# A change to a kernel

A Trainium2 kernel in raw Bass for eight cores. Each change is traced through the code before it is run; then its result is given, and at the end why.

## The inputs

From the reference program:

~~~python
kernel_name = 'mk_prb_d2_jaxref_r8_d1d3a8'
~~~

The reference program's inputs, by name, type and shape, before any split over the cores:

~~~text
L0_attn_x: float32 [4, 1024, 128]
L0_attn_WQ: float32 [128, 128]
L0_attn_WK: float32 [128, 128]
L0_attn_WO: float32 [128, 128]
L0_attn_Winv: float32 [128, 128]
L0_attn_U_b: float32 [128, 64]
L0_attn_V_b: float32 [128, 64]
L0_attn_W_b: float32 [128, 64]
L0_attn_bias_b: float32 [128]
L0_attn_U_t: float32 [128, 64]
L0_attn_V_t: float32 [128, 64]
L0_attn_W_t: float32 [128, 64]
L0_attn_X_t: float32 [128, 64]
L0_attn_bias_t: float32 [128]
L0_attn_alpha_bi: float32 []
L0_attn_alpha_tri: float32 []
L0_ffn_W1: float32 [8, 128, 512]
L0_ffn_b1: float32 [8, 512]
L0_ffn_W2: float32 [8, 256, 128]
L0_ffn_b2: float32 [8, 128]
L0_ffn_Wr: float32 [128, 8]
L0_ffn_br: float32 [8]
L1_attn_c_attn_w: float32 [128, 384]
L1_attn_c_attn_b: float32 [384]
L1_attn_c_proj_w: float32 [128, 128]
L1_attn_c_proj_b: float32 [128]
L1_ffn_w_freq_real: float32 [128, 128]
L1_ffn_w_freq_imag: float32 [128, 128]
L1_ffn_bias: float32 [128]
~~~

## The kernel

This version passes the check below. Parts that the changes do not touch are left out, as marked.

~~~python
from contextlib import ExitStack
import numpy as np
import concourse.bass as bass
from concourse import mybir
F32 = mybir.dt.float32
F32R = mybir.dt.float32r
ALU = mybir.AluOpType
ACT = mybir.ActivationFunctionType
AX = mybir.AxisListType
B, T, D, R = 4, 1024, 128, 64
E, HF = 8, 256
NH, HD = 16, 8
ST = 4
MASK = -10000.0
FAR = -1.0e38
EPS = 1e-5
N_CORES = 8
HALVES = N_CORES // B
P = 128
OWN = T // HALVES
NO = OWN // P
NG = OWN // ST
NTL = NO + 1
TOK = NTL * P
NX = NO + ST
CHUNKS = ((0, 3), (3, 5))
R_AT = (3, 2)
WARM = (10, 0)
LN2_AT = 5
QK_AT = E - 1
X2B = (6, 3)
SCALE = float(np.float32(1) / np.sqrt(np.float32(HD)))
LN1 = (slice(0, 3), slice(3, NX))
KW = 2 * NG + P
HG = 4
GH = NH // HG
KQ = 3 * HD
KM = KQ + 2
PARTS = ("local", "own", "other")
EARLY = dict(ident=P, Wr=E, br=E, desc=E, flag=1, nflag=1, otherm=1, low=2)
# ... lines 41 to 43 left out
def columns(pack):
    at, out = 0, {}
    for name, n in pack.items():
        out[name] = slice(at, at + n)
        at += n
    return out, at
class Chain:
    def __init__(self, eng, sem):
        self.eng, self.sem, self.n = eng, sem, 0
    def __call__(self, ins):
        self.n += 1
        ins.then_inc(self.sem, 1)
        self.eng.wait_ge(self.sem, self.n)
PAIRS = NO // 2
UNITS = HG * PAIRS
PW = 2 * P
SETS = 2 * len(PARTS)
MID = CHUNKS[0][1] * P
PIECES = [[("Q", 0, MID), ("K", 0, MID), ("K", MID, TOK), ("Q", MID, OWN)],
          [("Q", 0, MID), ("K", 0, MID), ("K", MID, TOK), ("Q", MID, OWN)]] + \
         [[("K", 0, OWN), ("K", OWN, TOK), ("Q", 0, OWN)]] * (HG - 2)
KZ = 3
MISC = "VYKMTU"
MB = 6
LEAD_MB = (6, 7, 6, 7, 4, 5, 6, 7, 4, 5, 4, 7, 6, 5)
AB = ((0, 1), (2, 3))
SB = (4, 5)
END_SB = (1, 3, 4, 5)
OB = 7
V_SLOTS = (((2, 5),), ((5, 6), (0, 2)))
EARLY_STEPS = [("K", 0, 0), ("K", 0, 1)]
GAP_STEPS = [("Y", 0, 0), ("V", 0, 0), ("K", 1, 0)]
# ... lines 76 to 99 left out
STEPS = late_steps()
ALL_STEPS = EARLY_STEPS + GAP_STEPS + STEPS
PIECE = {step[1:]: n for n, step in enumerate(s for s in ALL_STEPS if s[0] == "K")}
DVE_PIECE = PIECE[0, 2]
def fill_banks():
    steps = sum(kind in MISC for kind, _, _ in ALL_STEPS)
    order = LEAD_MB + (MB,) * (steps - len(LEAD_MB))
    return [(b, order[:n].count(b)) for n, b in enumerate(order)]
def score_bank(n):
    k = n - UNITS * SETS + 2 * len(END_SB)
    if k < 0:
        return SB[n % len(SB)], n - len(SB)
    return END_SB[k % len(END_SB)], n - len(END_SB) if k >= len(END_SB) - len(SB) else None
FILLS = fill_banks()
FILLS_OF = {b: sum(f[0] == b for f in FILLS) for b in (4, 5, 6, 7)}
SLOTS = 4
class Walk:
    def __init__(self):
        self.before = dict.fromkeys("VKANMSPOTYUF", 0)
    def run(self, do, steps):
        for step in steps:
            do(self, *step)
            self.before[step[0]] += 1
    def fills(self):
        return sum(self.before[k] for k in MISC)
    def misc(self):
        return FILLS[self.fills()][0]
    def of_bank(self):
        return FILLS[self.fills()][1]
    def piece(self):
        return self.before["K"]
def build(nc, a, out):
    with ExitStack() as ctx:
        def sb(name, shape, dt=F32):
            return ctx.enter_context(nc.sbuf_tensor(name, shape, dt))
        def sem(name):
            return ctx.enter_context(nc.semaphore(name))
        banks = ctx.enter_context(nc.psum_tensor("banks", [P, 8, 512], F32))
        bank = [banks[:, i, :] for i in range(8)]
        (early_at, early_n), (pack0_at, pack0_n), (pack1_at, pack1_n) = columns(EARLY), columns(PACK0), columns(PACK1)
        x = sb("x_tok", [P, NX, D])
# ... lines 141 to 143 left out
        e_ = {k: early[:, v] for k, v in early_at.items()}
        w = {k: pack0[:, v] for k, v in pack0_at.items()}
        w1 = {k: pack1[:, v] for k, v in pack1_at.items()}
        ident = e_["ident"]
# ... lines 148 to 150 left out
        xst, gsum = sb("xst", [P, NX, D]), sb("gsum", [P, 3, D])
        ones = sb("ones", [P, 512])
        xnT, z, zs = sb("xnT", [P, TOK]), sb("z", [P, TOK]), sb("zs", [P, TOK])
        carry = sb("carry", [P, 2])
        xh, xl = sb("xh", [P, TOK], F32R), sb("xl", [P, TOK], F32R)
        W1s = sb("W1s", [P, 2 * E, 2 * HF], F32R)
        KE = GH * TOK // (2 * HF)
        W1h, W1l = ([W1s[:, (k * KE + e) if e < KE else 2 * KE + k * (E - KE) + e - KE, :] for e in range(E)]
                    for k in range(2))
        LQ, LK, UB, UTb = sb("LQ", [P, 3 * R]), sb("LK", [P, 4 * R]), sb("UB", [P, D]), sb("UTb", [R + E + 1, D])
# ... lines 161 to 163 left out
        CW = max(hi - lo for lo, hi in CHUNKS) * P
# ... lines 165 to 199 left out
        expert_in = [sem(f"expert_in{e}") for e in range(E)]
        g_chain, d_chain = sem("g_chain"), sem("d_chain")
        g_const, mask_ready = sem("g_const"), sem("mask_ready")
        var_ready, root_ready = sem("var_ready"), sem("root_ready")
        ln_ready, xn_ready, xno_ready, gsum_ready = sem("ln_ready"), sem("xn_ready"), sem("xno_ready"), sem("gsum_ready")
        xT_ps, gT_ps, xT_ready, xl_ready = sem("xT_ps"), sem("gT_ps"), sem("xT_ready"), sem("xl_ready")
        scan_ready, z_ready = sem("scan_ready"), sem("z_ready")
        set1_ps, set1_sb, set2_ps, set2_sb = sem("set1_ps"), sem("set1_sb"), sem("set2_ps"), sem("set2_sb")
        bb_ready, g_ps, g_sb = sem("bb_ready"), sem("g_ps"), sem("g_sb")
        lg_ps, dif_ready, tanh_ready, w9_ready = sem("lg_ps"), sem("dif_ready"), sem("tanh_ready"), sem("w9_ready")
        w9_ps, w9T_ready, lg_used = sem("w9_ps"), sem("w9T_ready"), sem("lg_used")
        r_ps, r_act, r_dve = sem("r_ps"), sem("r_act"), sem("r_dve")
        w1h_ready, w1l_ready, w1l1_ready = sem("w1h_ready"), sem("w1l_ready"), sem("w1l1_ready")
        h_ps, sil_ready, h_used = sem("h_ps"), sem("sil_ready"), sem("h_used")
        y_ps, y_used = sem("y_ps"), sem("y_used")
        xn2_ready, xn2_ps, xn2T_ready, xn2l_ready = sem("xn2_ready"), sem("xn2_ps"), sem("xn2T_ready"), sem("xn2l_ready")
        wreph_ready, wrepl_ready, identr_ready = sem("wreph_ready"), sem("wrepl_ready"), sem("identr_ready")
# ... lines 217 to 227 left out
        def sub(c, t):
            return slice((t - CHUNKS[c][0]) * P, (t - CHUNKS[c][0] + 1) * P)
        def converted(piece):
            if piece == DVE_PIECE:
                return k0_ready, GH
            return qk_ready, piece + (piece < DVE_PIECE)
        def values_of(tile, h):
            lo = (tile * NH + h) * (HD + 1)
            return vall[:, lo:lo + 32]
        def pair(p):
            return slice(p * PW, (p + 1) * PW)
        def misc_full(eng, wk):
            eng.wait_ge(m_ps, wk.fills() + 1)
# ... lines 241 to 248 left out
            def layer1(wk, kind, g, i):
                if kind == "K" and wk.piece() == (PIECE[0, 1] if g == 0 else max(
                        PIECE[g, m] for m, v in enumerate(PIECES[g]) if v[0] == "K")):
                    sp.wait_ge(*converted(wk.piece()))
                    if g >= KZ:
                        sp.wait_ge(s_ps, (g - KZ + 1) * PAIRS * SETS)
                    n = TOK if g else PIECES[0][1][2]
                    for r in range(GH):
                        rows = slice(32 * r, 32 * r + 32)
                        sp.dma_start(kz[g % KZ][rows, r, 0:n].bitcast(F32),
                                     ks[rows, g % 2, 0:n].bitcast(F32)).then_inc(k_rows[g], 16)
# ... lines 260 to 269 left out
        def _(act):
            S = nc.scalar
# ... lines 272 to 276 left out
            def xn2_out(c):
                act.wait_ge(xn2_ps, c + 1)
                S.activation(xn2h[:, cols[c]], bank[X2B[c]][:, 0:width[c]], ACT.Copy).then_inc(xn2h_ready, 1)
            def xn2T_out(c):
                act.wait_ge(xn2l_ready, c + 1)
                S.activation(xn2T[:, cols[c]], bank[X2B[c]][:, 0:width[c]], ACT.Copy).then_inc(xn2T_ready, 1)
            def high(e):
                act.wait_ge(expert_in[e], 16)
                S.activation(W1h[e], experts[:, e, 0:2 * HF], ACT.Copy).then_inc(w1h_ready, 1)
            def xT_out(c):
                act.wait_ge(xl_ready, c + 1)
                S.activation(xnT[:, cols[c]], bank[6 + c][:, 0:width[c]], ACT.Copy).then_inc(xT_ready, 1)
            def xh_out(c):
                act.wait_ge(xT_ps, c + 1)
                S.activation(xh[:, cols[c]], bank[6 + c][:, 0:width[c]], ACT.Copy).then_inc(xh_ready, 1)
            def layer1(wk, kind, g, i):
                if kind == "K":
# ... lines 294 to 307 left out
                    S.activation(hp[piece % SLOTS][:, 0:n], o, ACT.Identity, scale=(lowq[:, :], e_["low"][:, 1:2])[k],
                                 bias=bl[:, k, g:g + 1]).then_inc(hp_ready if piece == DVE_PIECE else m_used[wk.misc()], 1)
                elif kind == "V":
                    misc_full(act, wk)
# ... lines 312 to 318 left out
                elif kind == "S":
# ... lines 320 to 323 left out
                    S.activation(pT[:, n % 8, :], bank[score_bank(n)[0]], ACT.Exp,
                                 bias=e_["otherm"] if PARTS[i // 2] == "other" else 0.0).then_inc(p_ready, 1)
                elif kind == "O":
                    act.wait_ge(p_used, len(PARTS) * (g + 1))
# ... lines 328 to 349 left out
            def others():
                act.wait_ge(ln_ready, 2)
                for t in range(NTL, NX):
                    S.activation(xst[:, t, :], x[:, t, :], ACT.Identity, scale=ln[:, 5, t:t + 1],
                                 bias=ln[:, 6, t:t + 1]).then_inc(xno_ready, 1)
                act.wait_ge(early_in, 16)
                S.activation(identr[:, :], ident, ACT.Copy).then_inc(identr_ready, 1)
            def folded():
                act.wait_ge(set2_ps, 1)
                S.activation(LQ[:, :], bank[6][:, 0:3 * R], ACT.Copy)
                S.activation(LK[:, 0:3 * R], bank[6][:, 3 * R:6 * R], ACT.Copy)
                S.activation(LK[:, 3 * R:4 * R], w["xt"], ACT.Copy)
                S.activation(UB[:, :], bank[6][:, 6 * R:6 * R + D], ACT.Identity, scale=w["al_rows"])
                S.activation(UT, bank[7][0:R, 0:D], ACT.Identity, scale=w["al_tri"][0:R, :])
                S.activation(b2a[0:1, :], bank[7][0:1, D:2 * D], ACT.Copy).then_inc(set2_sb, 1)
            def half_difference():
                act.wait_ge(dif_ready, 1)
                S.activation(gs[:, 3, :], gs[:, 2, :], ACT.Tanh, scale=0.5).then_inc(tanh_ready, 1)
            def routing_out():
                act.wait_ge(small_in, 2 * 16)
                act.wait_ge(w9_ps, 1)
                S.activation(w9T[:, 0:512], bank[6][R:R + E + 1, :], ACT.Copy)
                S.activation(w9T[:, 512:TOK], bank[6][R + 32:R + 32 + E + 1, 0:P], ACT.Copy).then_inc(w9T_ready, 1)
            for c in range(2):
                n = width[c]
                for e in range(E):
# ... lines 376 to 391 left out
                    if e == R_AT[c]:
                        act.wait_ge(r_ps, c * 5 + 1)
                        if c:
                            act.wait_ge(r_dve, 1)
                        S.activation(sa[:, 0:n], bank[6][:, 0:n], ACT.Copy).then_inc(r_act, 1)
                    if e == R_AT[c] + 1:
                        act.wait_ge(r_ps, c * 5 + 3)
                        S.activation(sc[:, 0:n], bank[6][0:R, 0:n], ACT.Copy).then_inc(r_act, 1)
                        if c == 0:
# ... lines 401 to 405 left out
                    if c == 0 and e == E - 1:
# ... lines 407 to 410 left out
                        S.activation(mloc_r[:, :], mloc[:, :], ACT.Copy).then_inc(identr_ready, 1)
                        S.activation(lowq[:, :], e_["low"][:, 0:1], ACT.Copy, scale=SCALE)
                        S.activation(bl[:, 1, :], w1["bqk"][:, HG:2 * HG], ACT.Identity, scale=e_["low"][:, 1:2])
                        S.activation(bqs[:, :], w1["bqk"][:, 0:HG], ACT.Copy, scale=SCALE).then_inc(identr_ready, 1)
                        act.wait_ge(identr_ready, 3)
                        S.activation(bl[:, 0, :], bqs[:, :], ACT.Identity, scale=e_["low"][:, 0:1]).then_inc(identr_ready, 1)
                    if c == 0 and e == 6:
                        act.wait_ge(g_ps, 1)
                        S.activation(aT[:, :, :], bank[7][:, 0:2 * D].rearrange("p (k n) -> p k n", k=2), ACT.Copy,
                                     scale=1.0 / D).then_inc(g_sb, 1)
                    if c == 1 and e == 0:
                        act.wait_ge(g_ps, 2)
                        S.activation(G[:, :], bank[7][:, 2 * D:3 * D], ACT.Copy).then_inc(g_sb, 1)
                    if c == 1 and e == LN2_AT:
                        xn2_out(0)
                    if c == 1 and e == LN2_AT + 1:
                        xn2T_out(0)
                    if c == 1 and e == QK_AT:
                        wk.run(layer1, EARLY_STEPS)
            S.activation(ln[:, 4, 0:1], ones[:, 0:1], ACT.Exp)
            wk.run(layer1, GAP_STEPS)
            xn2_out(1)
# ... lines 433 to 435 left out
        def _(pool):
            G_ = nc.gpsimd
# ... lines 438 to 443 left out
            def root(t, turn):
                pool.wait_ge(var_ready, turn)
                G_.tensor_tensor(ln[:, 2, t], ln[:, 1, t], power[:, t], ALU.pow).then_inc(root_ready, 1)
            def low(e):
                pool.wait_ge(w1h_ready, e + 1)
                G_.tensor_tensor(W1l[e], experts[:, e, 0:2 * HF], W1h[e].bitcast(F32),
                                 ALU.subtract).then_inc(w1l_ready, 1)
            root(LN1[0], 1)
            low(0)
            root(LN1[1], 2)
            pool.wait_ge(xn_ready, 2)
            pool.wait_ge(xno_ready, ST - 1)
            G_.tensor_tensor(gsum[:, 0, :], xst[:, NO, :], xst[:, NO + 1, :], ALU.add)
            link(G_.tensor_tensor(gsum[:, 1, :], xst[:, NO + 2, :], xst[:, NO + 3, :], ALU.add))
            G_.tensor_tensor(gsum[:, 2, :], gsum[:, 0, :], gsum[:, 1, :], ALU.add).then_inc(gsum_ready, 1)
            low(2)
            low(3)
            pool.wait_ge(rcount_in, 16)
            pool.wait_ge(scan_ready, 1)
            G_.tensor_tensor(z[:, 0:OWN], zs[:, 0:OWN], rcount[:, 0:OWN], ALU.mult).then_inc(z_ready, 1)
            for e in range(4, E):
                low(e)
            def masks_transposed():
                G_.memset(mstr[:, :], 0.0)
                link(G_.memset(mloc[:, :], 0.0))
                G_.affine_select(out=mstr[:, :], in_=mstr[:, :], compare_op=ALU.is_ge, fill=MASK,
                                 base=-(ST - 1), pattern=[[1, OWN]], channel_multiplier=-ST)
                link(G_.affine_select(out=mloc[:, :], in_=mloc[:, :], compare_op=ALU.is_ge, fill=MASK,
                                      base=0, pattern=[[1, P]], channel_multiplier=-1))
                for lo, other in ((0, 64), (64, 0)):
                    last = G_.memset(mloc[lo:lo + 64, other:other + 64], FAR)
                link(last)
                pool.sem_inc(mask_ready, 1)
            def clear():
                G_.memset(nm[:, :, :, :, :].bitcast(F32), 0.0)
                G_.memset(vall[:, (2 + NO) * NH * (HD + 1):], 0.0)
                G_.memset(vaug[:, :, :, HD:HD + 1], 1.0).then_inc(mask_ready, 1)
            def masks_clear():
                link(G_.memset(mask1[:, :, :], 0.0))
            def masks_global():
                G_.affine_select(out=mask1[:, :, 0:NG], in_=mask1[:, :, 0:NG], compare_op=ALU.is_ge, fill=MASK,
                                 base=-(ST - 1), pattern=[[P, NO], [-ST, NG]], channel_multiplier=1)
                pool.wait_ge(early_in, 16)
                G_.tensor_tensor(mask1[:, :, NG:2 * NG], ones[:, 0:NO * NG].rearrange("p (t k) -> p t k", t=NO),
                                 e_["otherm"].unsqueeze(2).broadcast_to([P, NO, NG]), ALU.mult)
            def masks_local():
                link(G_.affine_select(out=mask1[:, :, 2 * NG:KW], in_=mask1[:, :, 2 * NG:KW], compare_op=ALU.is_ge,
                                      fill=MASK, base=0, pattern=[[0, NO], [-1, P]], channel_multiplier=1))
                for lo, other in ((0, 64), (64, 0)):
                    last = G_.memset(mask1[lo:lo + 64, :, 2 * NG + other:2 * NG + other + 64], FAR)
                link(last)
                pool.sem_inc(mask_ready, 1)
            def weights_low():
                pool.wait_ge(wreph_ready, 1)
                G_.tensor_tensor(wrepl[:, :, :, :], wrep, wreph[:, :, :, :].bitcast(F32),
                                 ALU.subtract).then_inc(wrepl_ready, 1)
# ... lines 500 to 506 left out
            def layer1(wk, kind, g, i):
                if kind == "K" and wk.piece() != DVE_PIECE:
                    side, lo, hi = PIECES[g][i]
                    piece, n = wk.piece(), hi - lo
                    halves = kt[piece % SLOTS][:, 0:n], hp[piece % SLOTS][:, 0:n]
                    pool.wait_ge(m_used[wk.misc()], wk.of_bank() + 1)
                    if g >= 2 and side == "K":
                        pool.wait_ge(k_rows[g - 2], 16 * GH)
                    dst = qs[:, g, lo:hi] if side == "Q" else ks[:, g % 2, lo:hi]
                    G_.tensor_tensor(dst, halves[0], halves[1].bitcast(F32), ALU.subtract).then_inc(qk_ready, 1)
# ... lines 517 to 525 left out
        def _(dve):
            link = Chain(dve, d_chain)
            V = nc.vector
            def variance(t):
                even, odd = stats[:, t, 1], stats[:, t, 4]
                mean, var, s0, s1 = (ln[:, k, t] for k in (0, 1, 3, 4))
                V.tensor_tensor(s0, even, odd, ALU.add)
                V.tensor_tensor(s1, even, odd, ALU.subtract)
                link(V.tensor_tensor(var, stats[:, t, 2], stats[:, t, 5], ALU.add))
                V.tensor_scalar(mean, s0, 0.5, None, ALU.mult)
                V.tensor_scalar(var, var, 1.0 / D, EPS, ALU.mult, ALU.add)
                link(V.tensor_tensor(s1, s1, s1, ALU.mult))
                V.scalar_tensor_tensor(out=var, in0=s1, scalar=0.25, in1=var, op0=ALU.mult,
                                       op1=ALU.add).then_inc(var_ready, 1)
            def inverse_sd(t, turn):
                mean, var, r, s0, rstd, nmr = (ln[:, k, t] for k in (0, 1, 2, 3, 5, 6))
                dve.wait_ge(root_ready, turn)
                link(V.tensor_tensor(s0, r, r, ALU.mult))
                link(V.scalar_tensor_tensor(out=s0, in0=s0, scalar=-0.5, in1=var, op0=ALU.mult, op1=ALU.mult))
                link(V.scalar_tensor_tensor(out=rstd, in0=s0, scalar=1.5, in1=r, op0=ALU.add, op1=ALU.mult))
                if turn == 2:
                    link(V.scalar_tensor_tensor(out=nmr, in0=mean, scalar=-1.0, in1=rstd, op0=ALU.mult, op1=ALU.mult))
            def normalise(dst, t):
                return V.tensor_scalar(dst[:, t, :], x[:, t, :], ln[:, 0, t:t + 1], ln[:, 5, t:t + 1],
                                       ALU.subtract, ALU.mult)
            def statistics(lo, hi):
                for t in range(lo, hi):
                    last = V.bn_stats(stats[:, t, :], x[:, t, :])
                return last
            def normalise1(c):
                inverse_sd(LN1[c], c + 1)
                dve.sem_inc(ln_ready, 1)
                for t in range(*CHUNKS[c]):
                    last = normalise(xst, t)
                last.then_inc(xn_ready, 1)
            def x_low(c):
                dve.wait_ge(xh_ready, c + 1)
                V.tensor_tensor(xl[:, cols[c]], bank[6 + c][:, 0:width[c]], xh[:, cols[c]].bitcast(F32),
                                ALU.subtract).then_inc(xl_ready, 1)
# ... lines 565 to 576 left out
            def best_one():
                dve.wait_ge(lg_ps, 2)
                dve.wait_ge(early_in, 16)
                link(V.tensor_tensor(lg[:, :, :], bank[5][:, 3 * D:3 * D + NTL * E].rearrange("p (t e) -> p t e", t=NTL),
                                     e_["br"].unsqueeze(1).broadcast_to(wide), ALU.add))
                dve.sem_inc(lg_used, 1)
                top(lg[:, :, :], gt[:, 0, :, :], gs[:, 0, :], gs[:, 3, :])
            def second_best():
                link(V.scalar_tensor_tensor(out=gt[:, 1, :, :], in0=gt[:, 0, :, :], scalar=-3.0e38, in1=lg[:, :, :],
                                            op0=ALU.mult, op1=ALU.add))
                top(gt[:, 1, :, :], gt[:, 2, :, :], gs[:, 1, :], gs[:, 3, :])
                V.tensor_tensor(gs[:, 2, :], gs[:, 1, :], gs[:, 0, :], ALU.subtract).then_inc(dif_ready, 1)
            wide = [P, NTL, E]
            def top(logits, hot, best, tmp):
                link(V.tensor_reduce(best, logits, AX.X, ALU.max))
                link(V.tensor_tensor(hot, logits, best.unsqueeze(2).broadcast_to(wide), ALU.is_equal))
                link(V.tensor_tensor(hot, hot, e_["desc"].unsqueeze(1).broadcast_to(wide), ALU.mult))
                link(V.tensor_reduce(tmp, hot, AX.X, ALU.max))
                link(V.tensor_tensor(hot, hot, tmp.unsqueeze(2).broadcast_to(wide), ALU.is_equal))
            def running_sums():
                dve.wait_ge(gT_ps, 1)
                dve.wait_ge(g_const, 1)
                link(V.tensor_tensor_scan(zs[:, OWN:TOK], ones[:, 0:NG], bank[5][:, 0:P], 0.0, ALU.mult, ALU.add))
                link(V.tensor_tensor(carry[:, 0:1], zs[:, TOK - 1:TOK], e_["flag"], ALU.mult))
                V.tensor_tensor_scan(zs[:, 0:OWN], ones[:, 0:OWN], xnT[:, 0:OWN], carry[:, 0:1],
                                     ALU.mult, ALU.add).then_inc(scan_ready, 1)
                dve.wait_ge(scan_ready, 1)
                link(V.tensor_tensor(carry[:, 1:2], zs[:, OWN - 1:OWN], e_["nflag"], ALU.mult))
                dve.wait_ge(rcount_in, 16)
                V.scalar_tensor_tensor(out=z[:, OWN:TOK], in0=zs[:, OWN:TOK], scalar=carry[:, 1:2],
                                       in1=rcount[:, OWN:TOK], op0=ALU.add, op1=ALU.mult).then_inc(z_ready, 1)
            def routing():
                dve.wait_ge(tanh_ready, 1)
                V.tensor_scalar(gs[:, 0, :], gs[:, 3, :], -0.5, 0.5, ALU.mult, ALU.add)
                link(V.tensor_scalar(gs[:, 1, :], gs[:, 3, :], 0.5, 0.5, ALU.mult, ALU.add))
                V.tensor_tensor(gt[:, 0, :, :], gt[:, 0, :, :], gs[:, 0, :].unsqueeze(2).broadcast_to(wide), ALU.mult)
                link(V.tensor_tensor(gt[:, 2, :, :], gt[:, 2, :, :], gs[:, 1, :].unsqueeze(2).broadcast_to(wide), ALU.mult))
                V.tensor_tensor(w9[:, :, 1:E + 1], gt[:, 0, :, :], gt[:, 2, :, :], ALU.add).then_inc(w9_ready, 1)
            def statistics2(c, lo, hi):
                dve.wait_ge(y_used, c * E + E)
                return statistics(lo, hi)
            def normalise2(c):
                for t in range(*CHUNKS[c]):
                    last = normalise(xn2, t)
                last.then_inc(xn2_ready, 1)
            def tokens_low(c):
                dve.wait_ge(xn2h_ready, c + 1)
                V.tensor_tensor(xn2l[:, cols[c]], bank[X2B[c]][:, 0:width[c]], xn2h[:, cols[c]].bitcast(F32),
                                ALU.subtract).then_inc(xn2l_ready, 1)
            def weigh(c, e):
                k = c * E + e
                dve.wait_ge(w9_ready, 1)
                dve.wait_ge(y_ps, k + 1)
                if k:
                    dve.wait_ge(y_used, k)
                for t in range(*CHUNKS[c]):
                    last = V.scalar_tensor_tensor(out=x[:, t, :], in0=bank[4 + e % 2][:, sub(c, t)],
                                                  scalar=w9[:, t, e + 1:e + 2], in1=x[:, t, :],
                                                  op0=ALU.mult, op1=ALU.add)
                last.then_inc(y_used, 1)
            for c, (lo, hi) in enumerate(CHUNKS):
                n = width[c]
                for e in range(E):
                    for j in range(2):
                        u = c * 2 * E + 2 * e + j
                        dve.wait_ge(sil_ready, u + 1)
                        if u == 4:
                            dve.wait_ge(y_ps, 1)
                        V.scalar_tensor_tensor(out=actT[:, e % 2, j, 0:n], in0=bank[2 * (u % 2) + 1][:, 0:n],
                                               scalar=b1[:, 2 + j, e:e + 1], in1=sil[:, u % 2, 0:n],
                                               op0=ALU.add, op1=ALU.mult).then_inc(h_used, 1)
                        if u == 1:
                            x_low(1)
                        if u == 1:
                            best_one()
                        if u == 3:
                            running_sums()
                            second_best()
                    if c == 0 and e == 2:
                        routing()
                        weigh(0, 0)
                    if e == R_AT[c]:
                        dve.wait_ge(r_ps, c * 5 + 2)
                        dve.wait_ge(r_act, c * 2 + 1)
                        V.tensor_tensor(sB[:, 0:n], sa[:, 0:n], bank[7][:, 0:n], ALU.mult).then_inc(r_dve, 1)
                    if e == R_AT[c] + 1:
                        dve.wait_ge(r_ps, c * 5 + 4)
                        dve.wait_ge(r_act, c * 2 + 2)
                        V.tensor_tensor(tc[:, 0:n], sc[:, 0:n], bank[7][0:R, 0:n], ALU.mult).then_inc(r_dve, 1)
                        dve.wait_ge(r_dve, c * 4 + 2)
                        V.tensor_tensor(tri[:, cols[c]], tc[:, 0:n], bank[7][R:2 * R, 0:n], ALU.mult).then_inc(r_dve, 1)
                    if e == R_AT[c] + 2:
                        dve.wait_ge(r_ps, c * 5 + 5)
                        dve.wait_ge(y_used, c * E + e - 1)
                        V.tensor_tensor(x[:, lo:hi, :], x[:, lo:hi, :],
                                        bank[7][:, 0:n].rearrange("p (t d) -> p t d", d=D), ALU.add).then_inc(r_dve, 1)
                        dve.wait_ge(r_dve, c * 4 + 4)
                    if c * E + e >= 2:
                        weigh(*((c, e - 1) if e else (0, E - 1)))
                    if c and e == 0:
                        statistics2(0, 0, 1)
                    if c and e == 1:
                        link(statistics2(0, 1, CHUNKS[0][1]))
                    if c and e == LN2_AT - 3:
                        variance(slice(*CHUNKS[0]))
# ... lines 682 to 688 left out
            def layer1(wk, kind, g, i):
                if kind == "K" and wk.piece() == DVE_PIECE:
# ... lines 691 to 693 left out
                    for r in range(GH):
                        rows = slice(32 * r, 32 * r + 32)
                        V.scalar_tensor_tensor(out=kz[0][rows, r, lo:hi], in0=bank[wk.misc()][rows, 0:n],
                                                      scalar=w1["bqk"][rows, HG + g:HG + g + 1],
                                                      in1=hp[DVE_PIECE % SLOTS][rows, 0:n].bitcast(F32),
                                                      op0=ALU.add, op1=ALU.subtract).then_inc(k0_ready, 1)
                    dve.wait_ge(k0_ready, GH)
                    dve.sem_inc(m_used[wk.misc()], 1)
                elif kind == "Y":
                    lo, hi = CHUNKS[0] if i == 0 else (CHUNKS[1][0], NO)
                    misc_full(dve, wk)
                    V.tensor_tensor(x[:, lo:hi, :], x[:, lo:hi, :],
                                    bank[wk.misc()][:, 0:(hi - lo) * D].rearrange("p (t d) -> p t d", d=D),
                                    ALU.add).then_inc(m_used[wk.misc()], 1)
                    added.append((m_used[wk.misc()], wk.of_bank() + 1))
                elif kind == "A":
# ... lines 710 to 722 left out
                elif kind == "N":
                    top4 = mx[:, g % 2, :, :]
                    hi, lo = nm[:, g % 2, :, :, KQ], nm[:, g % 2, :, :, KQ + 1]
                    dve.wait_ge(a_used, 2 * GH * (g + 1))
                    V.tensor_scalar(hi, top4, -1.0, None, ALU.mult).then_inc(n_hi, 1)
                    dve.wait_ge(n_hi, g + 1)
                    V.scalar_tensor_tensor(out=lo, in0=top4, scalar=-1.0, in1=hi.bitcast(F32),
                                           op0=ALU.mult, op1=ALU.subtract).then_inc(n_ready, 1)
                elif kind == "M":
                    misc_full(dve, wk)
                    if g >= 2:
                        dve.wait_ge(s_ps, SETS * (g - 1))
                    V.tensor_tensor(qm[:, g % 2, :], bank[wk.misc()][:, 0:PW],
                                    qs[:, g // PAIRS, pair(g % PAIRS)].bitcast(F32), ALU.add).then_inc(qm_ready, 1)
                    dve.wait_ge(qm_ready, g + 1)
                    dve.sem_inc(m_used[wk.misc()], 1)
                elif kind == "T":
# ... lines 740 to 745 left out
                    V.tensor_tensor(on[:, 2 * p:2 * p + 2, heads * GH * HD:(heads + 1) * GH * HD]
                                    .rearrange("p t (r e) -> p t r e", r=GH),
                                    sums[:, :, :, 0:HD], inv.broadcast_to([P, 2, GH, HD]),
                                    ALU.mult).then_inc(m_used[wk.misc()], 1)
                elif kind == "F":
                    tiles = slice(2 * g, 2 * g + 2)
# ... lines 752 to 754 left out
                    V.tensor_tensor(x[:, tiles, :], x[:, tiles, :],
                                    bank[AB[g][0]][:, 0:PW].rearrange("p (t d) -> p t d", d=D),
                                    ALU.add).then_inc(out_ready, 1)
            added, wk = [], Walk()
            wk.run(layer1, EARLY_STEPS)
# ... lines 760 to 767 left out
        def _(pe):
            def mm(o, l, r_, first=True, last=True, **k):
                return pe.matmul(o, l, r_, start=first, stop=last, **k)
            cos, sin, nsin = (w1["dft"][:, k * D:(k + 1) * D] for k in range(3))
            real, imag = (w1["wf"][:, k * D:(k + 1) * D] for k in range(2))
            def transposes1(c):
                pe.wait_ge(xn_ready, c + 1)
                for t in range(*CHUNKS[c]):
                    last = pe.transpose(bank[6 + c][:, sub(c, t)], xst[:, t, :], ident)
                last.then_inc(xT_ps, 1)
            def warm_up(n):
                for _ in range(n):
                    mm(bank[3], kz0[:, 0, 0:P], kz0[:, 0, 0:512])
# ... lines 781 to 786 left out
            mm(bank[4][:, R:2 * R], w["Winv"], w["vb"][:, 0:R])
            pe.transpose(bank[4][:, 2 * R:2 * R + D], w["WO"], ident).then_inc(set1_ps, 1)
            warm_up(WARM[1])
            def logits(c):
                pe.wait_ge(xT_ready, c + 1)
                for t in range(*CHUNKS[c]):
                    last = mm(bank[5][:, 3 * D + t * E:3 * D + (t + 1) * E], xnT[:, t * P:(t + 1) * P], e_["Wr"])
                last.then_inc(lg_ps, 1)
            def folded():
                pe.wait_ge(xl_ready, 2)
                pe.wait_ge(set1_sb, 1)
                pe.wait_ge(bb_ready, 2)
                mm(bank[6][:, 0:3 * R], w["WQ"], w["vb"])
                mm(bank[6][:, 3 * R:6 * R], w["WK"], w["wb"])
                mm(bank[6][:, 6 * R:6 * R + D], w["ub"], woT[:, :])
                mm(bank[7][0:R, 0:D], w["ut"], woT[:, :])
                mm(bank[7][0:1, D:2 * D], bb[:, 1:2], woT[:, :]).then_inc(set2_ps, 1)
            def others_sum():
                pe.wait_ge(gsum_ready, 1)
                pe.wait_ge(lg_used, 1)
                pe.transpose(bank[5][:, 0:P], gsum[:, 2, :], ident).then_inc(gT_ps, 1)
            def hidden(c, e):
                n = width[c]
                pe.wait_ge(*((w1l1_ready, 1) if e == 1 else (w1l_ready, e + 1 - (e > 1))))
                for j in range(2):
                    u = c * 2 * E + 2 * e + j
                    if u >= 2:
                        pe.wait_ge(h_used, u - 1)
                    for half in range(2):
                        o, hcols = bank[2 * (u % 2) + half][:, 0:n], slice(half * HF + j * P, half * HF + (j + 1) * P)
                        mm(o, W1h[e][:, hcols], xh[:, cols[c]], True, False)
                        mm(o, W1h[e][:, hcols], xl[:, cols[c]], False, False)
                        last = mm(o, W1l[e][:, hcols], xh[:, cols[c]], False, True)
                    last.then_inc(h_ps, 1)
            def down(c, e):
                lo, hi = CHUNKS[c]
                pe.wait_ge(h_used, c * 2 * E + 2 * e + 2)
                if c * E + e >= 2:
                    pe.wait_ge(y_used, c * E + e - 1)
                for t in range(lo, hi):
                    for j in range(2):
                        last = mm(bank[4 + e % 2][:, sub(c, t)], actT[:, e % 2, j, sub(c, t)],
                                  experts[:, e, 2 * HF + j * D:2 * HF + (j + 1) * D], j == 0, j == 1)
                last.then_inc(y_ps, 1)
            def transposes2(c):
                pe.wait_ge(xn2_ready, c + 1)
                if c == 0:
                    pe.wait_ge(r_act, 4)
                for t in range(*CHUNKS[c]):
                    last = pe.transpose(bank[X2B[c]][:, sub(c, t)], xn2[:, t, :], ident)
                last.then_inc(xn2_ps, 1)
            def layer1(wk, kind, g, i):
                heads, p = g // PAIRS, g % PAIRS
                tiles = [slice(k * P, (k + 1) * P) for k in range(NO)]
                if kind in MISC:
                    if wk.of_bank():
                        pe.wait_ge(m_used[wk.misc()], wk.of_bank())
                    elif wk.misc() in SB:
                        pe.wait_ge(y_used, 2 * E)
                    o = bank[wk.misc()]
                if kind == "K":
# ... lines 848 to 947 left out
                elif kind == "Y":
                    lo, hi = CHUNKS[0] if i == 0 else (CHUNKS[1][0], NO)
                    if i == 0:
                        pe.wait_ge(g_sb, 2)
                    pe.wait_ge(xn2T_ready, i + 1)
                    for t in range(lo, hi):
# ... lines 954 to 969 left out
            for c, (lo, hi) in enumerate(CHUNKS):
                n, xc, zc = width[c], xnT[:, cols[c]], z[:, cols[c]]
                pe.wait_ge(xl_ready, c + 1)
                for e in range(E):
                    hidden(c, e)
                    if c == 0 and e < 2:
                        logits(e)
                    if c == 0 and e == 0:
                        transposes1(1)
                    if e == R_AT[c]:
                        if c == 0:
                            pe.wait_ge(set2_sb, 1)
                            pe.wait_ge(z_ready, 2)
                        else:
                            pe.wait_ge(r_dve, 4)
                            pe.wait_ge(g_sb, 2)
                        mm(bank[6][:, 0:n], LQ[:, 0:2 * R], xc).then_inc(r_ps, 1)
                        mm(bank[7][:, 0:n], LK[:, 0:2 * R], zc).then_inc(r_ps, 1)
                    if e == R_AT[c] + 1:
                        pe.wait_ge(r_act, c * 2 + 1)
                        mm(bank[6][0:R, 0:n], LQ[:, 2 * R:3 * R], xc).then_inc(r_ps, 1)
                        if c == 0:
                            pe.wait_ge(w9_ready, 1)
                            for t in range(NTL):
                                row, at = (R, t * P) if t < 4 else (R + 32, 0)
                                last = mm(bank[6][row:row + E + 1, at:at + P], w9[:, t, :], ident)
                            last.then_inc(w9_ps, 1)
                        pe.wait_ge(r_dve, c * 4 + 1)
                        mm(bank[7][:, 0:n], LK[:, 2 * R:4 * R], zc).then_inc(r_ps, 1)
                    if e == R_AT[c] + 2:
                        if c == 0:
                            pe.wait_ge(w9T_ready, 1)
                        pe.wait_ge(r_dve, c * 4 + 3)
                        for t in range(lo, hi):
                            s = sub(c, t)
                            mm(bank[7][:, s], sB[:, s], UB[:, :], True, False)
                            last = mm(bank[7][:, s], triw[:, t * P:(t + 1) * P], UTb[:, :], False, True)
                        last.then_inc(r_ps, 1)
                    if c == 1 and e == QK_AT:
                        pe.wait_ge(r_dve, 8)
                        pe.wait_ge(xn2T_ready, 1)
                        pe.wait_ge(wrepl_ready, 1)
                        wk.run(layer1, EARLY_STEPS)
                    if c == 0 and e == 2:
                        pe.wait_ge(scan_ready, 1)
                    if c == 0 and e == 1:
                        pe.wait_ge(set1_sb, 1)
                    if e or c:
                        down(*((c, e - 1) if e else (0, E - 1)))
                    if c == 0 and e == 1:
                        others_sum()
                        folded()
                    if c == 0 and e == 6:
                        pe.wait_ge(pack1_in, 16)
                        pe.wait_ge(r_dve, 4)
                        mm(bank[7][:, 0:D], real, cos, True, False)
                        mm(bank[7][:, 0:D], imag, sin, False, True)
                        mm(bank[7][:, D:2 * D], imag, cos, True, False)
                        mm(bank[7][:, D:2 * D], real, nsin, False, True).then_inc(g_ps, 1)
                    if c == 0 and e == 7:
                        pe.wait_ge(g_sb, 1)
                        mm(bank[7][:, 2 * D:3 * D], aT[:, 0, :], cos, True, False)
                        mm(bank[7][:, 2 * D:3 * D], aT[:, 1, :], nsin, False, True).then_inc(g_ps, 1)
                    if c == 1 and e == LN2_AT:
                        transposes2(0)
            down(1, E - 1)
# ... lines 1036 to 1039 left out
def constants(half):
    k = np.arange(P)
    low = np.zeros((P, 2))
# ... lines 1043 to 1047 left out
    made = dict(ident=np.eye(P), desc=np.tile(np.arange(E, 0, -1), (P, 1)), flag=np.full((P, 1), half),
                nflag=np.full((P, 1), 1 - half), otherm=np.full((P, 1), 0.0 if half else MASK), low=low,
                dft=np.concatenate([np.cos(angle), np.sin(angle), -np.sin(angle)], 1),
                rcount=np.tile(np.concatenate([own, other]), (P, 1)))
    return {n: np.ascontiguousarray(v, np.float32) for n, v in made.items()}
def spread(v):
    v = v.reshape(v.shape[:-1] + (NH, HD))
    hole = np.zeros(v.shape[:-1] + (32 - KQ,), np.float32)
    return np.concatenate([v, v, v, hole], -1)
def kernel(**inputs):
# ... lines 1058 to 1064 left out
    def rows(v, n=1):
        return np.broadcast_to(np.asarray(v).reshape(1, -1), (P, np.asarray(v).size))
    def join(pack, parts):
        got = [np.asarray(parts[n], np.float32).reshape(P, -1) for n in pack]
        assert [g.shape[1] for g in got] == list(pack.values())
        return np.ascontiguousarray(np.concatenate(got, 1))
# ... lines 1071 to 1084 left out
    bias2 = np.stack([np.tile(l1["c_proj_b"], 2), np.tile(sp["bias"], 2)])
    maps = []
    for core in range(N_CORES):
# ... lines 1088 to 1098 left out
    args = {n[:-5]: nc.dram_tensor(n, v.shape, mybir.dt.from_np(v.dtype), kind="ExternalInput").ap()
            for n, v in maps[0].items()}
    out = nc.dram_tensor("out_dram", (P, NO, D), F32, kind="ExternalOutput").ap()
# ... lines 1102 to 1104 left out
    for core in range(N_CORES):
# ... lines 1106 to 1109 left out
~~~

## The check

Each version is built for the chip and then run in the instruction-level simulator with its race detector on. The run must end, and the outputs must be finite and agree with the reference within bounds. A version can fail by a data race, a semaphore race, a deadlock, NaN or inf, wrong values, a read of memory that it has not written, or a refusal by the build. The simulator fills memory that was never written with NaN and refuses most reads of bytes that still belong to an earlier tile. The race detector takes semaphore waits and drains, with what follows from them, as order. Queue order serves between TensorE's matmuls and transposes, except in the row-tile case below; on another engine it does not order a compute instruction's write after an earlier compute instruction's read, whatever the distance. It also counts as data races, when nothing orders them, two engines on one PSUM bank and 32-partition quadrant, reads included; two matmuls from different row tiles of one tiling mode into one bank and quadrant; and two Pool instructions in which different Q7 cores both read or both write the same 16 partitions, the cores being counted from each operand's start partition. A wait on an engine's compute instruction covers its earlier compute instructions. Most reads of SBUF or PSUM bytes last written under another tensor's name are refused, padding included.

## Change 1, to the kernel above

~~~diff
--- before.py
+++ after.py
@@ -24,7 +24,7 @@
 TOK = NTL * P
 NX = NO + ST
 CHUNKS = ((0, 3), (3, 5))
-R_AT = (3, 2)
+R_AT = (4, 2)
 WARM = (10, 0)
 LN2_AT = 5
 QK_AT = E - 1
@@ -203,7 +203,7 @@
         var_ready, root_ready = sem("var_ready"), sem("root_ready")
         ln_ready, xn_ready, xno_ready, gsum_ready = sem("ln_ready"), sem("xn_ready"), sem("xno_ready"), sem("gsum_ready")
         xT_ps, gT_ps, xT_ready, xl_ready = sem("xT_ps"), sem("gT_ps"), sem("xT_ready"), sem("xl_ready")
-        scan_ready, z_ready = sem("scan_ready"), sem("z_ready")
+        carry_ready, scan_ready, z_ready = sem("carry_ready"), sem("scan_ready"), sem("z_ready")
         set1_ps, set1_sb, set2_ps, set2_sb = sem("set1_ps"), sem("set1_sb"), sem("set2_ps"), sem("set2_sb")
         bb_ready, g_ps, g_sb = sem("bb_ready"), sem("g_ps"), sem("g_sb")
         lg_ps, dif_ready, tanh_ready, w9_ready = sem("lg_ps"), sem("dif_ready"), sem("tanh_ready"), sem("w9_ready")
@@ -414,11 +414,11 @@
                         S.activation(bqs[:, :], w1["bqk"][:, 0:HG], ACT.Copy, scale=SCALE).then_inc(identr_ready, 1)
                         act.wait_ge(identr_ready, 3)
                         S.activation(bl[:, 0, :], bqs[:, :], ACT.Identity, scale=e_["low"][:, 0:1]).then_inc(identr_ready, 1)
-                    if c == 0 and e == 6:
+                    if c == 0 and e == 7:
                         act.wait_ge(g_ps, 1)
                         S.activation(aT[:, :, :], bank[7][:, 0:2 * D].rearrange("p (k n) -> p k n", k=2), ACT.Copy,
                                      scale=1.0 / D).then_inc(g_sb, 1)
-                    if c == 1 and e == 0:
+                    if c == 1 and e == 1:
                         act.wait_ge(g_ps, 2)
                         S.activation(G[:, :], bank[7][:, 2 * D:3 * D], ACT.Copy).then_inc(g_sb, 1)
                     if c == 1 and e == LN2_AT:
@@ -456,12 +456,12 @@
             G_.tensor_tensor(gsum[:, 0, :], xst[:, NO, :], xst[:, NO + 1, :], ALU.add)
             link(G_.tensor_tensor(gsum[:, 1, :], xst[:, NO + 2, :], xst[:, NO + 3, :], ALU.add))
             G_.tensor_tensor(gsum[:, 2, :], gsum[:, 0, :], gsum[:, 1, :], ALU.add).then_inc(gsum_ready, 1)
-            low(2)
-            low(3)
+            for e in range(2, 6):
+                low(e)
             pool.wait_ge(rcount_in, 16)
             pool.wait_ge(scan_ready, 1)
             G_.tensor_tensor(z[:, 0:OWN], zs[:, 0:OWN], rcount[:, 0:OWN], ALU.mult).then_inc(z_ready, 1)
-            for e in range(4, E):
+            for e in range(6, E):
                 low(e)
             def masks_transposed():
                 G_.memset(mstr[:, :], 0.0)
@@ -593,13 +593,16 @@
                 link(V.tensor_tensor(hot, hot, e_["desc"].unsqueeze(1).broadcast_to(wide), ALU.mult))
                 link(V.tensor_reduce(tmp, hot, AX.X, ALU.max))
                 link(V.tensor_tensor(hot, hot, tmp.unsqueeze(2).broadcast_to(wide), ALU.is_equal))
-            def running_sums():
+            def others_sums():
                 dve.wait_ge(gT_ps, 1)
                 dve.wait_ge(g_const, 1)
-                link(V.tensor_tensor_scan(zs[:, OWN:TOK], ones[:, 0:NG], bank[5][:, 0:P], 0.0, ALU.mult, ALU.add))
-                link(V.tensor_tensor(carry[:, 0:1], zs[:, TOK - 1:TOK], e_["flag"], ALU.mult))
+                link(V.tensor_tensor_scan(zs[:, OWN:TOK], ones[:, 0:NG], bank[7][:, 0:P], 0.0, ALU.mult, ALU.add))
+                V.tensor_tensor(carry[:, 0:1], zs[:, TOK - 1:TOK], e_["flag"], ALU.mult).then_inc(carry_ready, 1)
+            def own_sums():
+                dve.wait_ge(carry_ready, 1)
                 V.tensor_tensor_scan(zs[:, 0:OWN], ones[:, 0:OWN], xnT[:, 0:OWN], carry[:, 0:1],
                                      ALU.mult, ALU.add).then_inc(scan_ready, 1)
+            def others_mean():
                 dve.wait_ge(scan_ready, 1)
                 link(V.tensor_tensor(carry[:, 1:2], zs[:, OWN - 1:OWN], e_["nflag"], ALU.mult))
                 dve.wait_ge(rcount_in, 16)
@@ -640,21 +643,30 @@
                     for j in range(2):
                         u = c * 2 * E + 2 * e + j
                         dve.wait_ge(sil_ready, u + 1)
-                        if u == 4:
-                            dve.wait_ge(y_ps, 1)
+                        if j == 0 and c * E + e >= 2:
+                            dve.wait_ge(y_ps, c * E + e - 1)
                         V.scalar_tensor_tensor(out=actT[:, e % 2, j, 0:n], in0=bank[2 * (u % 2) + 1][:, 0:n],
                                                scalar=b1[:, 2 + j, e:e + 1], in1=sil[:, u % 2, 0:n],
                                                op0=ALU.add, op1=ALU.mult).then_inc(h_used, 1)
                         if u == 1:
                             x_low(1)
-                        if u == 1:
+                        if u == 3:
                             best_one()
-                        if u == 3:
-                            running_sums()
+                        if u == 5:
                             second_best()
-                    if c == 0 and e == 2:
-                        routing()
-                        weigh(0, 0)
+                        if u == 6:
+                            others_sums()
+                        if u == 7:
+                            routing()
+                            weigh(0, 0)
+                            weigh(0, 1)
+                        if u == 8:
+                            own_sums()
+                            weigh(0, 2)
+                        if u == 9:
+                            others_mean()
+                    if c * E + e >= 4:
+                        weigh(*((c, e - 1) if e else (0, E - 1)))
                     if e == R_AT[c]:
                         dve.wait_ge(r_ps, c * 5 + 2)
                         dve.wait_ge(r_act, c * 2 + 1)
@@ -671,8 +683,6 @@
                         V.tensor_tensor(x[:, lo:hi, :], x[:, lo:hi, :],
                                         bank[7][:, 0:n].rearrange("p (t d) -> p t d", d=D), ALU.add).then_inc(r_dve, 1)
                         dve.wait_ge(r_dve, c * 4 + 4)
-                    if c * E + e >= 2:
-                        weigh(*((c, e - 1) if e else (0, E - 1)))
                     if c and e == 0:
                         statistics2(0, 0, 1)
                     if c and e == 1:
@@ -803,8 +813,8 @@
                 mm(bank[7][0:1, D:2 * D], bb[:, 1:2], woT[:, :]).then_inc(set2_ps, 1)
             def others_sum():
                 pe.wait_ge(gsum_ready, 1)
-                pe.wait_ge(lg_used, 1)
-                pe.transpose(bank[5][:, 0:P], gsum[:, 2, :], ident).then_inc(gT_ps, 1)
+                pe.wait_ge(set2_sb, 1)
+                pe.transpose(bank[7][:, 0:P], gsum[:, 2, :], ident).then_inc(gT_ps, 1)
             def hidden(c, e):
                 n = width[c]
                 pe.wait_ge(*((w1l1_ready, 1) if e == 1 else (w1l_ready, e + 1 - (e > 1))))
@@ -976,15 +986,6 @@
                         logits(e)
                     if c == 0 and e == 0:
                         transposes1(1)
-                    if e == R_AT[c]:
-                        if c == 0:
-                            pe.wait_ge(set2_sb, 1)
-                            pe.wait_ge(z_ready, 2)
-                        else:
-                            pe.wait_ge(r_dve, 4)
-                            pe.wait_ge(g_sb, 2)
-                        mm(bank[6][:, 0:n], LQ[:, 0:2 * R], xc).then_inc(r_ps, 1)
-                        mm(bank[7][:, 0:n], LK[:, 0:2 * R], zc).then_inc(r_ps, 1)
                     if e == R_AT[c] + 1:
                         pe.wait_ge(r_act, c * 2 + 1)
                         mm(bank[6][0:R, 0:n], LQ[:, 2 * R:3 * R], xc).then_inc(r_ps, 1)
@@ -1010,23 +1011,33 @@
                         pe.wait_ge(xn2T_ready, 1)
                         pe.wait_ge(wrepl_ready, 1)
                         wk.run(layer1, EARLY_STEPS)
-                    if c == 0 and e == 2:
-                        pe.wait_ge(scan_ready, 1)
                     if c == 0 and e == 1:
                         pe.wait_ge(set1_sb, 1)
+                    if c == 0 and e == 2:
+                        pe.wait_ge(lg_used, 1)
                     if e or c:
                         down(*((c, e - 1) if e else (0, E - 1)))
+                    if e == R_AT[c]:
+                        if c == 0:
+                            pe.wait_ge(set2_sb, 1)
+                            pe.wait_ge(z_ready, 2)
+                        else:
+                            pe.wait_ge(r_dve, 4)
+                            pe.wait_ge(g_sb, 2)
+                        mm(bank[6][:, 0:n], LQ[:, 0:2 * R], xc).then_inc(r_ps, 1)
+                        mm(bank[7][:, 0:n], LK[:, 0:2 * R], zc).then_inc(r_ps, 1)
                     if c == 0 and e == 1:
+                        folded()
+                    if c == 0 and e == 2:
                         others_sum()
-                        folded()
-                    if c == 0 and e == 6:
+                    if c == 0 and e == 7:
                         pe.wait_ge(pack1_in, 16)
                         pe.wait_ge(r_dve, 4)
                         mm(bank[7][:, 0:D], real, cos, True, False)
                         mm(bank[7][:, 0:D], imag, sin, False, True)
                         mm(bank[7][:, D:2 * D], imag, cos, True, False)
                         mm(bank[7][:, D:2 * D], real, nsin, False, True).then_inc(g_ps, 1)
-                    if c == 0 and e == 7:
+                    if c == 1 and e == 0:
                         pe.wait_ge(g_sb, 1)
                         mm(bank[7][:, 2 * D:3 * D], aT[:, 0, :], cos, True, False)
                         mm(bank[7][:, 2 * D:3 * D], aT[:, 1, :], nsin, False, True).then_inc(g_ps, 1)
~~~

### Trace

**Step 1. The hunks, in order.**
- `R_AT = (4, 2)`: the chunk 0 routing stages move from e=3,4,5 to e=4,5,6 on PE, ACT and DVE (banks 6 and 7, `r_ps`, `r_act`, `r_dve`).
- New semaphore `carry_ready`.
- ACT: the `aT` copy moves to c=0 e=7 and the `G` copy to c=1 e=1 (bank 7, `g_ps`, `g_sb`).
- Pool: `low(4)` and `low(5)` now come before the `scan_ready` wait.
- DVE: `running_sums` splits into `others_sums` (now reading bank 7), `own_sums` and `others_mean`.
- DVE loop: an `actT` guard for every e, later `best_one`, `second_best` and `routing`, and `weigh` moved in front of the three `R_AT` blocks.
- PE: `others_sum` goes to bank 7 behind `set2_sb`; the first `R_AT` matmuls come after `down`; the `scan_ready` wait is replaced by `lg_used` at e=2; the transform matmuls run one trip later.

**Step 2. Does bank 5 stay safe?** Logits sit in `bank[5][:, 3 * D...]`, read by `best_one` at u=3. The first `down` into bank 5 is `down(0,1)` at PE e=2. It follows `pe.wait_ge(lg_used, 1)`, and `lg_used` rises after a `link` on that read. Reaching u=3 on DVE needs hidden(0,1), and `lg_ps` 2 needs `logits(1)`; both precede the wait in PE order. Closed by the `lg_used` wait.

**Step 3. Bank 7 for the transposed sum.** PE e=1 runs `folded()`, preceded by `xT_ready` 2 in `logits(1)` and by `xl_ready` 2, so the earlier readers of bank 7 are finished. At e=2 `others_sum` waits `set2_sb` 1, raised by ACT's last copy in `folded`, which covers its earlier ones. DVE reads bank 7 at u=6 after `gT_ps`. The next PE write is at e=4 behind `z_ready` 2, whose DVE increment follows that scan. No overlap remains. The call positions of ACT's `folded` and `half_difference` and the `high` copies are in left-out lines; the later `set2_sb` and `dif_ready` dependencies cannot be checked against them.

**Step 4. Pool and the sums.** hidden(0,4) needs `w1l_ready` 4: `low` 0, 2, 3, 4. hidden(0,5) needs 5, adding `low(5)`. Both now precede `pool.wait_ge(scan_ready, 1)`. DVE's `own_sums` at u=8 needs hidden(0,4), so the old Pool order would have been circular and the new one is not. `carry[:, 0:1]` is written with `carry_ready`, and `own_sums` waits for 1. `others_mean` waits `scan_ready` 1, and `z_ready` reaches 2 through Pool and DVE. The printed chain ends.

**Step 5. `actT` and the early weighing.** The slot `actT[:, e % 2]` was read by `down` of trip e-2. The guard `y_ps >= c * E + e - 1` gives 1 at e=2, 3 at e=4 and 7 at c=1 e=0, exactly that `down`. `down(0,2)` at PE e=3 waits `y_used` 1, and `weigh(0, 0)` at u=7 needs only hidden(0,3), already issued. `down(0,3)` at e=4 waits `y_used` 2, from `weigh(0, 1)`, also at u=7. No cycle.

**Step 6. The moved transform.** PE c=0 e=7 waits `r_dve` 4, raised by DVE at e=6. ACT takes `g_ps` 1 at e=7, and PE at c=1 e=0 waits `g_sb` 1. ACT copies `G` at c=1 e=1, and PE waits `g_sb` 2 at c=1 e=2 before it reuses bank 7. Closed by that wait.

**Step 7. `weigh` in front of the routing blocks: is `x` still ordered?** The old order was the e == R_AT+2 block first, then `weigh`. At the old e=5 the weighs done were 0 to 3, so `y_used` would finally be 4, and `dve.wait_ge(y_used, c * E + e - 1)` asked for 4: all of them.

New counts for c=0: `weigh` 0 and 1 at u=7; 2 at u=8; 3 at the end of e=4; 4 at e=5; 5 at e=6. R_AT+2 is 6. So the DVE queue at e=6 reads:
- STT for u=12 and u=13 into `actT`.
- `weigh(0, 5)`: waits `y_ps` 6 and `y_used` 5, then three `scalar_tensor_tensor` that read and write `x[:, t, :]` for t=0,1,2; the last raises `y_used` to 6.
- The e == R_AT+2 block: `dve.wait_ge(r_ps, 5)`, then `dve.wait_ge(y_used, 5)`, since 0 + 6 - 1 = 5.
- `V.tensor_tensor(x[:, lo:hi, :], x[:, lo:hi, :], bank[7]...)` over tiles 0 to 2.

The wait for 5 was already met when `weigh(0, 5)` began. It says nothing about that weigh's own writes, which would need 6.

**Step 8. Does another wait close it?** `r_ps` 5 comes from PE's e=6 block, issued before `down(0,5)`. `weigh(0, 5)` itself depends on `down(0,5)` through `y_ps` 6, so `r_ps` 5 cannot follow from the weigh's completion. The e=4 and e=5 blocks are not entered at e=6, and no `link` stands between the two. Both instructions are on VectorE: the Trainium skill's VectorE page states that the DRAIN between DVE operations does not make a same-engine read after write safe, with stale tails measured when no semaphore lies between. The add therefore reads, and overwrites, `x` written by an instruction that nothing has awaited.

**Step 9. Chunk 1.** R_AT[1]+2 = 4. At c=1 e=4 `weigh(1, 3)` is k=11, raising `y_used` to 12, while the block waits 8 + 4 - 1 = 11. The same gap recurs on tiles 3 and 4. The following `dve.wait_ge(r_dve, c * 4 + 4)` orders only what comes after the add.

**Step 10. Forecast.** Banks 5, 6 and 7, the sums and the `actT` reuse hold in the printed lines. The open possibility is a hang through unseen ACT positions, which no printed line establishes. The fault present on every schedule is the pair `weigh(0, 5)` and the routing add on `x`, with a wait one short after the reordering. The race detector should report a data race on SBUF `x` at c=0 e=6.

Verdict before the run: it fails with a data race (chance of passing: 4 in 100).

### Result

The version failed with a data race.

~~~text
RaceCondition: Single-core race (core 0)
READ(x_tok) without proper synchronization with prior op WRITE(x_tok) which is DVE instruction #93, but this READ is only synchronized with DVE instructions through #90.
Prior Instruction I-801 : DVE TensorScalarPtr wait:S[y_used]>=5 out=[dt.float32@x_tok_set:[[1024, 128], [1, 128]]] in=[dt.float32@banks_set+2560:[[4096, 128], [1, 128]], dt.float32@w9_set+6:[[45, 128], [1, 1]], dt.float32@x_tok_set:[[1024, 128], [1, 128]]] op0=AluOpType.mult reverse0=False op1=AluOpType.add reverse1=False apply_transpose=False is_tensor_scalar_addr=False is_scalar_tensor_tensor=True is_tensor_tensor_scan=False negate_second_output=False 
Current Instruction I-806 : DVE TensorTensor wait:S[y_used]>=5 out=[dt.float32@x_tok_set:[[1024, 128], [1, 384]]] in=[dt.float32@x_tok_set:[[1024, 128], [1, 384]], dt.float32@banks_set+3584:[[4096, 128], [1, 384]]] op=AluOpType.add  update:S[r_dve]++1
~~~

## Trying a fix

Steps 7 to 9 found it: I-801, DVE #93, is `weigh(0, 5)` and I-806 the routing add on `x_tok`, whose wait `y_used` >= 5 reaches only #90. The add needs 6 there and 12 at c=1 e=4, which is `c * E + e` in both chunks.

~~~diff
--- before.py
+++ after.py
@@ -680,5 +680,5 @@
                     if e == R_AT[c] + 2:
                         dve.wait_ge(r_ps, c * 5 + 5)
-                        dve.wait_ge(y_used, c * E + e - 1)
+                        dve.wait_ge(y_used, c * E + e)
                         V.tensor_tensor(x[:, lo:hi, :], x[:, lo:hi, :],
                                         bank[7][:, 0:n].rearrange("p (t d) -> p t d", d=D), ALU.add).then_inc(r_dve, 1)
~~~

At e=6 of chunk 0 the add waits for 6 and at e=4 of chunk 1 for 12, each count raised by the `weigh` just in front of it. Those weighs need only `down(0,5)` and `down(1,3)`, which PE reaches without this add, so no cycle arises. The wait on `r_dve` still orders the add before the next `weigh`. What remains is a later fault in left-out ACT lines or another reordered access that the first report hid. Chance of passing: 86 in 100.

The patched version passed the check.

The patched version passed the check but was not run on a chip. The patch cures the fault: the add now follows the `weigh` before it, as `x` requires. It takes back no part of the change. Corrections: "reaches only #90" is not the `y_used` wait, which covers `weigh(0, 4)`; `r_ps` 5 reaches `tri`. "need only" omits `y_used` 5 and 11 and `w9_ready`.

## Why change 1 failed

The deciding rule is the Trainium skill's VectorE page: DRAIN does not make a same-engine read after write safe. Before the change the routing block stood ahead of that trip's `weigh`, so its threshold covered every weigh already issued. Harm on a chip is unclear: the page measured staleness with adjacent operations and says one intervening operation removes it; the reported write has two more weigh writes behind it, and the adjacent tile 2 is read last.

The trace in hindsight. The forecast was right, by the right cause: step 7 decided it, and step 8 ruled out `r_ps` as cover. One loose line: step 1's "an `actT` guard for every e"; the code has `c * E + e >= 2`, so the first two trips carry none, while step 5's values 1, 3 and 7 recount correctly. Another is step 5's "needs only hidden(0,3)": `weigh(0, 0)` also waits for `y_ps` 1 and `w9_ready`, and `routing` in front of it waits for `tanh_ready`, whose ACT call position is left out. Step 9's second fault stood in the failing version; the patched version does not have it. Steps 3 and 10 left ACT's unseen call positions open; the patched version keeps them and ended, which settles that doubt for the simulator.

To carry over. When an in-place accumulation on VectorE is moved ahead of another update of the same tensor, recompute the second update's semaphore threshold to include the moved write, unless another wait or an explicit drain already covers it, since the skill's VectorE page says the DRAIN after every DVE op does not make a read after a write safe there.
